# A change to a kernel

A Trainium2 kernel in raw Bass. Each change is traced through the code before it is run; then its result is given, and at the end why.

## The inputs

From the reference program:

~~~python
kernel_name = 'mk_adj_resnorm_d4_adj_r2_ae16e1'
~~~

The reference program's inputs, by name, type and shape:

~~~text
x: float32 [16, 512, 128]
adj: float32 [512, 512]
L0_gnn_alpha_train: float32 [512]
L0_gnn_w: float32 [128, 128]
L0_gnn_d: float32 [128]
L0_gnn_fc_in_w: float32 [128, 128]
L0_gnn_fc_in_b: float32 [128]
L1_gnn_W1: float32 [256, 128]
L1_gnn_b1: float32 [256]
L1_gnn_g1: float32 [256]
L1_gnn_be1: float32 [256]
L1_gnn_W2: float32 [128, 256]
L1_gnn_b2: float32 [128]
L1_gnn_g2: float32 [128]
L1_gnn_be2: float32 [128]
L2_gnn_W: float32 [128, 384]
L3_gnn_W: float32 [128, 128]
L3_gnn_a: float32 [256, 1]
~~~

## The kernel

This version passes the check below. Parts that the changes do not touch are left out, as marked.

~~~python
from contextlib import ExitStack
from math import factorial
import concourse.bass as bass
from concourse import mybir
F32 = mybir.dt.float32
F32R = mybir.dt.float32r
BF16 = mybir.dt.bfloat16
ALU = mybir.AluOpType
ACT = mybir.ActivationFunctionType
AX = mybir.AxisListType
P = 128
B, N, D = 16, 512, 128
NT = N // P
STEPS = 8
DT = 1.0 / STEPS
BABY = 3
H, HD = 4, D // 4
CH = 256 // P
EPS = 1e-5
MASKED = -1.0e30
CREDIT = 2
SLOPE = 0.2
def after(b, per, k=None):
    return (b + CREDIT) * per + (per if k is None else k)
def hold(eng, gate):
    eng.sem_inc(gate, 1)
# ... lines 27 to 34 left out
def setup_constants(nc, ctx, m, ins, bank):
    def sb(name, shape, dt=F32):
        return ctx.enter_context(nc.sbuf_tensor(name, shape, dt))
    m.X = sb("X", [P, B, NT, D])
    m.ident = sb("ident", [P, P])
    m.identb = sb("identb", [P, P], BF16)
    m.neg_half = sb("neg_half", [P, 16])
    m.mask_ij = sb("mask_ij", [P, NT, N], BF16)
    m.mask_ji = sb("mask_ji", [P, NT, N], BF16)
    m.ah_at = nc.sbuf_base
    m.AhT = [sb("AhT_hi", [P, NT, N], F32R), sb("AhT_lo", [P, NT, N], F32R)]
def pairs(eng, steps, depth, step, first=0, last=None, loop_to=None):
    def alive(s):
        return [0 <= s - k < steps for k in range(depth)]
    lead = (depth - 1) + (depth - 1) % 2
    lead = max(lead, first - first % 2)
    for s in range(first, lead):
        step(s, s % 2, alive(s), s // 2)
    loop_to = steps if loop_to is None else loop_to
    with eng.Fori(lead // 2, loop_to // 2) as r:
        for parity in range(2):
            step(r * 2 + parity, parity, [True] * depth, r)
    for s in range(loop_to, steps + depth - 1 if last is None else last + 1):
        step(s, s % 2, alive(s), s // 2)
def tile_of(X, b, t):
    return X[:, bass.ds(b, 1), t].rearrange("p a d -> p (a d)")
def batch_of(X, b):
    return X[:, bass.ds(b, 1)].rearrange("p a t d -> p (a t) d")
def batch_flat(X, b):
    return X[:, bass.ds(b, 1)].rearrange("p a t d -> p (a t d)")
class Norm:
    def __init__(self, nc, ctx, m, name):
        self.m = m
        self.stats = [ctx.enter_context(nc.sbuf_tensor(f"{name}_stats{k}", [P, 4, 6], F32)) for k in range(2)]
        self.aggr = [ctx.enter_context(nc.sbuf_tensor(f"{name}_aggr{k}", [P, 4, 2], F32)) for k in range(2)]
        self.rstd = [ctx.enter_context(nc.sbuf_tensor(f"{name}_rstd{k}", [P, 4], F32)) for k in range(2)]
        self.shift = [ctx.enter_context(nc.sbuf_tensor(f"{name}_shift{k}", [P, 4], F32)) for k in range(2)]
        self.s_shift = ctx.enter_context(nc.semaphore(f"{name}_shifted"))
        self.gate = ctx.enter_context(nc.semaphore(f"{name}_gate"))
        self.s_stats, self.s_aggr, self.s_eps, self.s_rstd, self.s_x = (
            ctx.enter_context(nc.semaphore(f"{name}_{x}")) for x in ("stats", "aggr", "eps", "rstd", "x"))
    def credit_dve(self, dve, per=1):
        dve.sem_inc(self.s_stats, 4 * CREDIT * per)
        dve.sem_inc(self.s_aggr, 4 * CREDIT * per)
    def credit_apply(self, eng, per=1):
        eng.sem_inc(self.s_x, 4 * CREDIT * per)
    def credit_pool(self, pool, per=1):
        pool.sem_inc(self.s_eps, CREDIT * per)
        pool.sem_inc(self.s_rstd, CREDIT * per)
    def statistics(self, dve, i, parity, r):
        dve.wait_ge(self.s_eps, i - 1)
        for k in range(4):
            dve.bn_stats(self.stats[parity][:, k], r[:, k]).then_inc(self.s_stats, 1)
    def aggregate(self, dve, i, parity):
        dve.wait_ge(self.s_stats, i * 4 + 4)
        hold(dve, self.gate)
        for k in range(4):
            dve.bn_aggr(self.aggr[parity][:, k], self.stats[parity][:, k]).then_inc(self.s_aggr, 1)
    def root(self, pool, i, parity):
        rstd = self.rstd[parity]
        pool.wait_ge(self.s_aggr, i * 4 + 4)
        pool.wait_ge(self.s_x, (i - 1) * 4)
        hold(pool, self.gate)
        pool.tensor_scalar(rstd[:], self.aggr[parity][:, :, 1], EPS, 1.0, ALU.add, ALU.mult).then_inc(self.s_eps, 1)
        pool.wait_ge(self.s_eps, i + 1)
        pool.tensor_tensor(rstd[:], rstd[:], self.m.neg_half[:, 0:4], ALU.pow).then_inc(self.s_rstd, 1)
    def root_and_shift(self, pool, i, parity):
        rstd, shift = self.rstd[parity], self.shift[parity]
        pool.wait_ge(self.s_aggr, i * 4 + 4)
        pool.wait_ge(self.s_x, (i - 1) * 4)
        hold(pool, self.gate)
        pool.tensor_scalar(rstd[:], self.aggr[parity][:, :, 1], EPS, 1.0, ALU.add, ALU.mult).then_inc(self.s_shift, 1)
        pool.tensor_scalar(shift[:], self.aggr[parity][:, :, 0], -1.0, 1.0, ALU.mult, ALU.mult).then_inc(self.s_eps, 1)
        pool.wait_ge(self.s_shift, (i - CREDIT) * 2 + 1)
        pool.wait_ge(self.s_eps, i + 1)
        pool.tensor_tensor(rstd[:], rstd[:], self.m.neg_half[:, 0:4], ALU.pow).then_inc(self.s_shift, 1)
        pool.wait_ge(self.s_shift, (i - CREDIT) * 2 + 2)
        pool.tensor_tensor(shift[:], shift[:], rstd[:], ALU.mult).then_inc(self.s_rstd, 1)
    def apply_act(self, act, i, parity, r, out):
        act.wait_ge(self.s_rstd, i + 1)
        hold(act, self.gate)
        for k in range(4):
            act.activation(out(k), r[:, k], ACT.Identity, scale=self.rstd[parity][:, k:k + 1],
                           bias=self.shift[parity][:, k:k + 1]).then_inc(self.s_x, 1)
    def apply(self, eng, i, parity, r, out):
        eng.wait_ge(self.s_rstd, i + 1)
        hold(eng, self.gate)
        for k in range(4):
            eng.tensor_scalar(out(k), r[:, k], self.aggr[parity][:, k, 0:1], self.rstd[parity][:, k:k + 1],
                              ALU.subtract, ALU.mult).then_inc(self.s_x, 1)
def layer0(nc, m, ins, bank, L1):
    GB = 2
    groups = B // GB
    with ExitStack() as own:
        def sb(name, shape, dt=F32):
            return own.enter_context(nc.sbuf_tensor(name, shape, dt))
        sems = []
        def sem(name):
            sems.append(nc.alloc_semaphore("l0_" + name))
            return sems[-1]
# ... lines 135 to 143 left out
        G = [sb(f"G{k}", [P, BABY, NT, GB * D]) for k in range(2)]
# ... lines 145 to 147 left out
        norm = Norm(nc, own, m, "n0")
# ... lines 149 to 179 left out
        Y = sb("Y", [P, 2, NT])
# ... lines 181 to 211 left out
        gate = sem("gate")
# ... lines 213 to 251 left out
        LAST = {
# ... lines 253 to 273 left out
        def _(sp):
# ... lines 275 to 284 left out
            with sp.Fori(1, groups) as g:
                for bb in range(GB):
# ... lines 287 to 291 left out
                    sp.dma_start(Xf[bb][:], batch_of(m.X, b)).then_inc(x_st[bb], 16)
# ... lines 293 to 298 left out
            sp.dma_start(L1.w1[:], ins["L1_gnn_W1"].rearrange("(c p) d -> p c d", p=P)).then_inc(la_w_in, 16)
            sp.dma_start(flat(L1.w2[:]), ins["L1_gnn_W2"]).then_inc(la_w_in, 16)
            sp.wait_ge(g_ps, after(B - 1, NT))
            with nc.allow_non_contiguous_dma(reason="256 words once"):
                sp.dma_start(L1.a3[:], ins["L3_gnn_a"].rearrange("(k p) a -> p (k a)", p=P)).then_inc(a3_in, 16)
            with nc.allow_non_contiguous_dma(reason="a few hundred words once"):
                for k, n in enumerate(("b1", "g1", "be1")):
                    sp.dma_start(L1.par1[:, k], ins[f"L1_gnn_{n}"].rearrange("(c p) -> p c", p=P)).then_inc(la_par_in, 16)
                for k, n in enumerate(("b2", "g2", "be2")):
                    sp.dma_start(L1.par2[:, k], ins[f"L1_gnn_{n}"].rearrange("(p a) -> p a", a=1)).then_inc(la_par_in, 16)
# ... lines 309 to 315 left out
        def _(act):
# ... lines 317 to 339 left out
            def batch_high(b, par, nth):
                act.wait_ge(la_a_ps, after(b - 2, 1))
                act.wait_ge(norm.s_x, (nth + 1 + CREDIT) * 8)
                hold(act, gate)
                act.copy(flat(Xa[par][0][:]), batch_flat(m.X, b)).then_inc(la_x_hi, 1)
# ... lines 345 to 348 left out
            def hidden_out(b, par):
                act.wait_ge(la_par_in, 6 * 16)
                for c in range(CH):
                    act.wait_ge(la_h_ps, after(b, CH, c + 1))
                    act.activation(Hb[:, bass.ds(b, 1), c].rearrange("p a n -> p (a n)"),
                                   bank[2 + 2 * par + c][:], ACT.Identity,
                                   bias=L1.par1[:, 0, c:c + 1]).then_inc(la_h_sb, 1)
# ... lines 356 to 358 left out
            def step(s, par, alive, nth):
                for what, k in order_of(s, "ACT"):
# ... lines 361 to 371 left out
                    elif what == "z":
                        t = k % NT
                        if k < NT:
                            act.wait_ge(g_sb, after(s * GB - 1, NT, t + 1))
                            act.wait_ge(h_ps, after(s - 2, 2 * NT))
                            act.copy(z[0][:, t], G[1 - par][:, 2, t]).then_inc(z_hi, 1)
# ... lines 378 to 442 left out
        def _(pool):
# ... lines 444 to 448 left out
            pool.memset(m.neg_half[:], -0.5).then_inc(pool_c, 1)
# ... lines 450 to 456 left out
            def x_low(k, b):
                pool.wait_ge(x_hi, after(b, 1))
                pool.tensor_tensor(flat(Xr[k][1][:]), flat(Xf[k][:]), flat(Xr[k][0][:].bitcast(F32)),
                                   ALU.subtract).then_inc(x_lo, 1)
            def batch_low(b, par):
                pool.wait_ge(la_x_hi, after(b, 1))
                pool.tensor_tensor(flat(Xa[par][1][:]), batch_flat(m.X, b), flat(Xa[par][0][:].bitcast(F32)),
                                   ALU.subtract).then_inc(la_x_lo, 1)
            x_low(0, 0)
            for t in range(2):
                pool.wait_ge(p_Lh, t + 1)
                pool.tensor_tensor(Lr[1][:, t], L[:, t], Lr[0][:, t].bitcast(F32), ALU.subtract).then_inc(p_Ll, 1)
            x_low(1, 1)
            def step(s, par, alive, nth):
                if isinstance(s, int) and s == 0:
                    pool.wait_ge(c_Y1, NT)
                    for t in range(NT):
                        pool.tensor_scalar(dY[:, t], m.ident[:], Y[:, 0, t:t + 1], 1.0, ALU.mult, ALU.mult).then_inc(p_dY, 1)
# ... lines 475 to 488 left out
                if isinstance(s, int) and s == 1:
                    pool.wait_ge(v_deg, 2)
                    pool.wait_ge(pool_c, 4)
                    pool.tensor_tensor(dinv[:], deg[:, 2], m.neg_half[:, 0:NT], ALU.pow).then_inc(p_dinv, 1)
# ... lines 493 to 495 left out
            pool.wait_ge(norm.s_x, (groups + CREDIT) * 8)
# ... lines 497 to 510 left out
        def _(dve):
# ... lines 512 to 524 left out
            dve.tensor_scalar(col[:, 3, :], ea[:], 1.0, None, ALU.add).then_inc(v_col, 1)
# ... lines 526 to 528 left out
            dve.tensor_scalar(c_c, col[:, 4, :], DT / 2, None, ALU.mult).then_inc(v_col, 1)
            dve.wait_ge(v_col, 3)
            dve.tensor_scalar(c_d, c_c, -1.0, 1.0 - DT, ALU.mult, ALU.add).then_inc(v_col, 1)
            dve.wait_ge(v_col, 4)
            for t in range(NT + 1):
                if t < NT:
                    dve.wait_ge(a_in[t], 16)
                    dve.tensor_scalar(L[:, t], A[:, t], c_c[:, t:t + 1], None, ALU.mult).then_inc(v_Ls, 1)
                if t:
                    s = slice(t * P - P, t * P)
                    dve.wait_ge(v_Ls, t)
                    dve.scalar_tensor_tensor(out=L[:, t - 1, s], in0=m.ident[:], scalar=c_d[:, t - 1:t],
                                             in1=L[:, t - 1, s], op0=ALU.mult, op1=ALU.add).then_inc(v_L, 1)
# ... lines 542 to 544 left out
            dve.tensor_scalar(d_col[:], d_col[:], DT, None, ALU.mult).then_inc(v_dc, 1)
            def low(mat, q, high_done, done):
                dve.wait_ge(high_done, q + 1)
                dve.tensor_tensor(mat[1][:, q], psum_h[q % 2][:], mat[0][:, q].bitcast(F32), ALU.subtract).then_inc(done, 1)
            def aggregate_low(b, par):
                dve.wait_ge(la_a_hi, after(b, 1))
                dve.tensor_tensor(agT[par][1][:], bank[par][:], agT[par][0][:].bitcast(F32), ALU.subtract).then_inc(la_a_lo, 1)
            c_view = cB[:].rearrange("p (g i) d -> p g i d", i=BABY)
            def step(s, par, alive, nth):
                for what, k in order_of(s, "DVE"):
                    if what in STAGE and not alive[STAGE[what]]:
                        continue
                    if what == "y":
                        bb, i = divmod(k, BABY)
                        dve.wait_ge(y_hi, after(s * GB + bb, BABY, i + 1))
                        dve.tensor_tensor(yT[bb][i][1][:], psum_y[i][:], yT[bb][i][0][:].bitcast(F32),
                                          ALU.subtract).then_inc(y_lo, 1)
                    elif what == "g":
# ... lines 563 to 567 left out
                        dve.tensor_tensor(G[par][:, :, t, bb * D:bb * D + D],
                                          psum_g[t % 2][:, 0:BABY * D].rearrange("p (g d) -> p g d", g=BABY),
                                          bias[:, t], ALU.add).then_inc(g_sb, 1)
                    elif what == "z":
                        t = k % NT
                        dve.wait_ge(z_hi, after(s - 1, 2 * NT, k + 1))
                        dve.tensor_tensor(z[1][:, t], G[1 - par][:, 2, t] if k < NT else zf[:, t],
                                          z[0][:, t].bitcast(F32), ALU.subtract).then_inc(z_lo, 1)
                    elif what == "p":
                        t = k % NT
                        dve.wait_ge(h_ps, after(s - 1, 2 * NT, k + 1))
                        if k < NT:
                            dve.wait_ge(norm.s_x, after(s - 2, 8))
                        else:
                            dve.wait_ge(z_lo, after(s - 1, 2 * NT, k + 1))
                        dve.tensor_tensor(zf[:, t], psum_h[k % 2][:, 0:GB * D],
                                          G[1 - par][:, 1 if k < NT else 0, t], ALU.add).then_inc(h_sb, 1)
# ... lines 585 to 595 left out
                    elif what == "#l":
                        dve.wait_ge(c_LT, k + 1)
                        dve.tensor_tensor(LT[1][:, k], LT_BANKS[k][:], LT[0][:, k].bitcast(F32), ALU.subtract).then_inc(v_LT, 1)
                    elif what == "#k":
                        dve.wait_ge(p_Lh, k + 1)
                        dve.tensor_tensor(Lr[1][:, k], L[:, k], Lr[0][:, k].bitcast(F32), ALU.subtract).then_inc(v_Ll, 1)
                    elif what == "#R":
                        dve.wait_ge(t_R, k)
                        for n, f in enumerate(RV_SCALES[k]):
                            dve.tensor_scalar(RV[:, RV_FIRST[k] + n], bank[7][:, n * D:n * D + D], f, None,
                                              ALU.mult).then_inc(v_R, 1)
                    elif what == "#P" and k < 8:
# ... lines 608 to 610 left out
                        dve.scalar_tensor_tensor(out=flat(Pf[:, 0:k + 1]), in0=flat(RV[:, 8 - k:9]),
                                                 scalar=DT * factorial(k), in1=flat(Pf[:, 0:k + 1]),
                                                 op0=ALU.mult, op1=ALU.add).then_inc(v_P, 1)
                    elif what == "#P" and k == 8:
                        dve.wait_ge(v_P, 8)
                        dve.wait_ge(pool_c, 13)
                        dve.tensor_tensor(Pf[:], Pf[:], coef[:].rearrange("p (j a) -> p j a", a=1).broadcast_to([P, 9, D]),
                                          ALU.mult).then_inc(v_P, 1)
                        dve.wait_ge(v_P, 9)
                        dve.tensor_tensor(Pf[:, 0], Pf[:, 0], m.ident[:], ALU.add).then_inc(v_Ph, 1)
                    elif what == "#P":
                        dve.wait_ge(v_Ph, 1)
                        dve.wait_ge(c_Ph, 1)
                        dve.tensor_tensor(flat(Pj[1][:]), flat(Pf[:]), flat(Pj[0][:].bitcast(F32)),
                                          ALU.subtract).then_inc(v_Pl, 1)
# ... lines 626 to 629 left out
                    elif what == "#m":
                        dve.wait_ge(c_AT, k + 1)
                        dve.tensor_scalar(m.mask_ji[:, k], T_BANK[:], 0.0, MASKED, ALU.is_equal,
                                          ALU.mult).then_inc(v_mji, 1)
# ... lines 634 to 640 left out
                    elif what == "#b":
                        if k == 1:
                            dve.wait_ge(c_cB, 3)
                            dve.wait_ge(pool_c, 13)
                            dve.tensor_tensor(cB[:], cB[:], coef[:].rearrange("p (j a) -> p j a", a=1).broadcast_to([P, 9, D]),
                                              ALU.mult).then_inc(v_cs, 1)
# ... lines 647 to 651 left out
                        for t in range(NT):
                            dve.scalar_tensor_tensor(out=bias[:, t], in0=c_view[:, :, k], scalar=Y[:, k - 1, t:t + 1],
                                                     in1=c_view[:, :, 0] if k == 1 else bias[:, t],
                                                     op0=ALU.mult, op1=ALU.add).then_inc(v_bias, 1)
                        if k == 2:
                            dve.wait_ge(v_bias, 2 * NT)
                    elif what == "#i":
                        dve.tensor_scalar(flat(m.mask_ij[:]), flat(A[:]), 0.0, MASKED, ALU.is_equal, ALU.mult).then_inc(v_mij, 1)
# ... lines 660 to 664 left out
                    elif what == "#G":
# ... lines 666 to 668 left out
                        dve.tensor_tensor(deg[:, 1], deg[:, 0], diag[:], ALU.subtract).then_inc(v_deg, 1)
                        dve.wait_ge(v_deg, 1)
                        dve.scalar_tensor_tensor(out=deg[:, 2], in0=deg[:, 1], scalar=1.0, in1=deg[:, 3], op0=ALU.add,
                                                 op1=ALU.add).then_inc(v_deg, 1)
                    elif what == "#a":
                        aggregate_low(k, k % 2)
                    elif what == "#w":
# ... lines 676 to 681 left out
                        dve.tensor_copy(L1.W3T[:], bank[7][:, 0:D]).then_inc(wt_c, 1)
# ... lines 683 to 685 left out
                    elif what == "#v":
                        dve.wait_ge(wa_ps, 1)
                        for n, (col, f) in enumerate(((0, 1.0), (1, 1.0 - SLOPE), (1, SLOPE))):
                            dve.tensor_scalar(m.WX[:, D + n:D + n + 1], bank[7][:, col:col + 1], f, None, ALU.mult).then_inc(wa_c, 1)
                    elif what == "#D":
                        dve.wait_ge(t_AT, NT)
                        dve.wait_ge(v_mij, 1)
                        for t in range(NT):
                            s_ = slice(t * P, t * P + P)
                            dve.tensor_tensor(A[:, t, s_], A[:, t, s_], m.ident[:], ALU.add).then_inc(v_As, 1)
                        dve.wait_ge(v_As, NT)
                        dve.wait_ge(p_dinv, 1)
                        for t in range(NT):
                            dve.tensor_scalar(A[:, t], A[:, t], dinv[:, t:t + 1], None, ALU.mult).then_inc(v_As, 1)
                    elif what == "#A":
                        dve.wait_ge(c_Ah, k + 1)
                        dve.scalar_tensor_tensor(out=m.AhT[1][:, k], in0=T_BANK[:], scalar=dinv[:, k:k + 1],
                                                 in1=m.AhT[0][:, k].bitcast(F32), op0=ALU.mult,
                                                 op1=ALU.subtract).then_inc(v_Ah, 1)
# ... lines 705 to 721 left out
        def _(pe):
# ... lines 723 to 745 left out
            def step(s, par, alive, nth):
                for what, k in order_of(s, "PE"):
# ... lines 748 to 844 left out
                    elif what == "#v":
                        pe.wait_ge(wt_c, 1)
                        pe.wait_ge(a3_in, 16)
                        pe.matmul(bank[7][:, 0:2], L1.W3T[:], L1.a3[:], start=True, stop=True).then_inc(wa_ps, 1)
# ... lines 849 to 856 left out
            def aggregate(b, par):
                if isinstance(b, int) and b == 0:
                    pe.wait_ge(v_Ah, NT)
                pe.wait_ge(la_x_lo, after(b, 1))
                pe.wait_ge(la_a_lo, after(b - 2, 1))
                for k in range(NT):
                    last = three_pass(pe, bank[par][:], [h[:, k] for h in Xa[par]],
                                      [h[:, k] for h in m.AhT], start=(k == 0), stop=(k == NT - 1))
                last.then_inc(la_a_ps, 1)
# ... lines 866 to 885 left out
def split(dve, high, low, src, s_high, n_high, s_low):
    dve.tensor_copy(high, src).then_inc(s_high, 1)
    dve.wait_ge(s_high, n_high)
    return dve.tensor_tensor(low, src, high.bitcast(F32), ALU.subtract).then_inc(s_low, 1)
class Layer1:
    def __init__(self, nc, m):
        self.first = nc.sbuf_base
        self.at = nc.sbuf_base
        def at(name, shape, dt=F32):
# ... lines 895 to 928 left out
def layer1_rest(nc, ctx, m, bank, L1, spent):
    with ExitStack() as own:
        def sb(name, shape):
            return own.enter_context(nc.sbuf_tensor(name, shape, F32))
        def sem(name):
            return own.enter_context(nc.semaphore(name))
        sb("layer1_kept", [P, (L1.kept - L1.first) // 4])
        mv, ve, ms = sb("bn1_mv", [P, CH, 2]), sb("bn1_ve", [P, CH]), sb("bn1_ms", [P, CH])
        hf = [sb(f"hf{k}", [P, CH, N]) for k in range(2)]
        agg, eps, root, out = sem("bn1_agg"), sem("bn1_eps"), sem("bn1_root"), sem("bn1_out")
        relu = sem("relu")
        o_ps, o_sb, o_st = (sem(f"o_{x}") for x in ("in_psum", "out", "stats"))
        Hb, W2T, O, st2, par1, par2, aff1 = L1.Hb, L1.W2T, m.O, L1.st2, L1.par1, L1.par2, L1.aff1
        block = own.enter_context(nc.Block())
        @block.gpsimd
        def _(pool):
            for c in range(CH):
                pool.wait_ge(agg, c + 1)
                pool.tensor_scalar(ve[:, c:c + 1], mv[:, c, 1:2], EPS, 1.0, ALU.add, ALU.mult).then_inc(eps, 1)
                pool.wait_ge(eps, c + 1)
                pool.tensor_tensor(ve[:, c:c + 1], ve[:, c:c + 1], m.neg_half[:, 0:1], ALU.pow).then_inc(root, 1)
            pool.wait_ge(root, CH)
            nc.clear_and_free_semaphores(spent)
        @block.scalar
        def _(act):
# ... lines 954 to 963 left out
            pairs(act, B, 1, step, first=2)
        @block.vector
        def _(dve):
            for c in range(CH):
                dve.bn_aggr(mv[:, c], L1.st1[:, c].rearrange("p b s -> p (b s)")).then_inc(agg, 1)
            dve.sem_inc(o_sb, CREDIT)
            for c in range(CH):
                one = slice(c, c + 1)
                dve.wait_ge(root, c + 1)
                dve.tensor_tensor(aff1[:, 0, one], ve[:, one], par1[:, 1, one], ALU.mult).then_inc(out, 1)
                dve.wait_ge(out, 3 * c + 1)
                dve.tensor_tensor(ms[:, one], mv[:, c, 0:1], aff1[:, 0, one], ALU.mult).then_inc(out, 1)
                dve.wait_ge(out, 3 * c + 2)
                dve.tensor_tensor(aff1[:, 1, one], par1[:, 2, one], ms[:, one], ALU.subtract).then_inc(out, 1)
            def step(s, par, alive, nth):
# ... lines 979 to 983 left out
                if alive[0]:
                    dve.wait_ge(o_ps, after(s, 1))
                    dve.tensor_scalar(O[:, bass.ds(s, 1)].rearrange("p a n -> p (a n)"), bank[par][:],
                                      par2[:, 0, 0:1], None, ALU.add).then_inc(o_sb, 1)
            pairs(dve, B, 2, step)
        @block.tensor
        def _(pe):
# ... lines 991 to 997 left out
            pairs(pe, B, 1, step)
def staged(text):
    return [(word.split(":")[0], int(word.split(":")[1])) for word in text.split()]
def layer3(nc, own, m, bank, out, rl1_at, ready):
    at = [172352]
    def sb(name, shape, dt=F32):
        return own.enter_context(nc.sbuf_tensor(name, shape, dt))
    def over(name, shape, dt=F32):
        words = 1
        for n in shape[1:]:
            words *= n
        t = nc.alloc_sbuf_tensor_at(name, shape, dt, offset=at[0])
        at[0] += -(-words * (2 if dt == BF16 else 4) // 32) * 32
        return t
    def sem(name):
        return own.enter_context(nc.semaphore("c_" + name))
    WX, wB = m.WX, m.wB
    Xf = [over(f"Xc{k}", [P, NT, D]) for k in range(2)]
    xT = [over(f"xTc{k}", [P, N]) for k in range(2)]
    Wh = [over(f"Wh{k}", [P, NT, D + 4]) for k in range(2)]
    xTr = over("xTr3", [P, N], F32R)
    junk = [over(f"junk3{k}", [P, N], BF16) for k in range(2)]
    dg = [over(f"dg{k}", [P, NT, P], BF16) for k in range(2)]
    r = [over(f"rc{k}", [P, NT, D]) for k in range(2)]
    onesb = over("onesb", [P, P], BF16)
    rl = [over("rl0", [P, NT, N]), nc.alloc_sbuf_tensor_at("rl1", [P, NT, N], F32, offset=rl1_at)]
# ... lines 1024 to 1029 stand in the diff
    FROM = slice(1, D + 4)
    S1, S2_REST, S2_SLOPE = D + 1, D + 2, D + 3
    const = sem("const")
    x_f = sem("x_copied")
    x_ps = sem("x_turned"); x_c = sem("xT_out"); x_hi = sem("xT_high")
    wh_ps = sem("Wh_in_psum"); wh_c = sem("Wh_out")
    s2_ps = sem("s2_rows"); s1_ps = sem("s1_rows")
    s_mx = sem("row_max")
    e_m = sem("max_terms")
    d_g = sem("diagonals")
    relu = sem("relu")
    r_ps = sem("mask_and_rows"); e_s = sem("e_summed")
    ex = sem("exp_done"); av = sem("values")
# ... lines 1043 to 1055 stand in the diff
        return bank[4] if is_batch(b, 0) else bank[0]
    def s2_bank(b):
        return bank[5] if is_batch(b, 0) else bank[2]
    def half(b, k):
        return bank[4 + k] if is_batch(b, 0) else bank[0] if k else bank[3]
    def s1_bank(b):
        return bank[4] if is_batch(b, 0) else bank[1]
    def in_order(item, items):
        def step(s, par, alive, nth):
            for name, st in items:
                if alive[st]:
                    item(name, s - st, (par + st) % 2, nth + (par - st) // 2)
        return step
    third = Memory()
    def sync(sp):
        for k in range(2):
            sp.sem_inc(stored[k], 16)
        def step(s, par, alive, nth):
            if alive[0]:
                sp.wait_ge(norm.s_x, after(s, 4))
                hold(sp, gate)
                sp.dma_start(out[bass.ds(s, 1)].rearrange("a (t p) d -> p (a t) d", p=P),
                             r[par][:]).then_inc(stored[par], 16)
        pairs(sp, LAST - 1, 1, step)
        step(LAST - 1, 0, [True], LAST // 2)
        sp.wait_ge(last_x, 2)
        sp.dma_start(half_of_out(0), r[1][:, 0:2]).then_inc(stored[1], 16)
        sp.wait_ge(last_stored, 16)
        for k in range(2):
            sp.wait_ge(stored[k], 16 + 16 * (B // 2))
    def half_of_out(h):
        return out[LAST:LAST + 1].rearrange("a (t p) d -> p (a t) d", p=P)[:, 2 * h:2 * h + 2]
    def act_last_store(act):
        act.wait_ge(last_x, 4)
        act.dma_start(half_of_out(1), r[1][:, 2:4]).then_inc(last_stored, 16)
    def pool_constants(pool):
# ... lines 1092 to 1097 stand in the diff
    def pool_copy(pool, s, par, first=False):
        pool.wait_ge(x_ps, after(s - 2, 1))
        pool.wait_ge(ready["X"], after(s, 4))
        if not first:
            pool.wait_ge(norm.s_x, after(s - 4, 4))
        hold(pool, gate)
        pool.tensor_copy(flat(Xf[par][:]), batch_flat(m.X, s)).then_inc(x_f, 1)
    def pool_last_root(pool):
        rstd, aggr = norm.rstd[1], norm.aggr[1]
# ... lines 1107 to 1123 stand in the diff
    def pool_rest(pool):
        def step(s, par, alive, nth):
            if alive[0]:
                pool_copy(pool, s, par)
            pool_norm(pool, s - 3, 1 - par, s if alive[0] else B - 1)
        pairs(pool, B, 4, step, first=4)
    def act_credits(act):
        act.sem_inc(x_c, CREDIT)
        act.sem_inc(x_hi, CREDIT)
# ... lines 1133 to 1136 left out
    def act_items(act):
        def item(name, b, par, nth):
            what, k = name[0], int(name[1]) if name[-1].isdigit() else 0
            if name == "XR":
# ... lines 1141 to 1143 left out
            elif what == "X":
# ... lines 1145 to 1160 left out
            elif what == "G":
# ... lines 1162 to 1170 left out
        return item
    def act_last(act, item):
        item("L3", LAST, 1, LAST // 2)
        item("E0", LAST, 1, LAST // 2)
        for k in range(2, NT):
            act.wait_ge(e_s, after(LAST, NT, k + 1))
            act.activation(pr[1][:, k], pr[1][:, k], ACT.Exp).then_inc(ex, 1)
        act_last_store(act)
    def dve_credits(dve):
# ... lines 1180 to 1184 left out
        norm.credit_dve(dve)
    def dve_items(dve):
        def item(name, b, par, nth):
            what, k = name[0], int(name[1]) if name[-1].isdigit() else 0
            if what == "m":
                dve.wait_ge(s2_ps, after(b, 1))
                dve.wait_ge(s_mx, after(b, NT, k - 1))
                hold(dve, gate)
                dve.tensor_tensor_reduce(out=junk[k % 2][:], in0=s2_bank(b)[:], in1=m.mask_ij[:, k],
                                         scale=1.0, scalar=3.0 * MASKED, op0=ALU.add, op1=ALU.max,
                                         accum_out=mx[par][:, k:k + 1]).then_inc(s_mx, 1)
            elif what == "e":
# ... lines 1197 to 1200 left out
                dve.scalar_tensor_tensor(out=pr[par][:, k], in0=bank[4 + k % 2][:],
                                         scalar=Wh[par][:, k, S2_SLOPE:S2_SLOPE + 1], in1=rl[par][:, k],
                                         op0=ALU.add, op1=ALU.add).then_inc(e_s, 1)
            elif name == "c0":
                dve.wait_ge(s_mx, after(b, NT))
                dve.wait_ge(wh_c, after(b, 2))
                dve.scalar_tensor_tensor(out=em[par][:, 0], in0=Wh[par][:, :, S1], scalar=SLOPE - 1.0, in1=mx[par][:],
                                         op0=ALU.mult, op1=ALU.subtract).then_inc(e_m, 1)
            elif name == "c1":
                dve.wait_ge(e_m, after(b, 2, 1))
                dve.wait_ge(d_g, after(b - 2, NT))
                dve.scalar_tensor_tensor(out=em[par][:, 1], in0=mx[par][:], scalar=-SLOPE, in1=em[par][:, 0],
                                         op0=ALU.mult, op1=ALU.min).then_inc(e_m, 1)
# ... lines 1214 to 1219 left out
            elif what == "r":
                h, t = divmod(k, 2)
                if t == 0:
                    dve.wait_ge(rcp, after(b, 2, h + 1))
                    dve.wait_ge(stored[par], (nth + 1) * 16)
                dve.scalar_tensor_tensor(out=r[par][:, k], in0=out_bank[h][:, t * (D + 2) + 1:t * (D + 2) + D + 1],
                                         scalar=rec[par][:, k:k + 1], in1=tile_of(m.X, b, k),
                                         op0=ALU.mult, op1=ALU.add).then_inc(res, 1)
# ... lines 1228 to 1235 stand in the diff
            for name in (f"d{h}", f"r{2 * h}", f"r{2 * h + 1}"):
                item(name, LAST, 1, LAST // 2)
            dve.wait_ge(res, after(LAST, NT, 2 * h + 2))
            for k in range(2 * h, 2 * h + 2):
                dve.bn_stats(norm.stats[1][:, k], r[1][:, k]).then_inc(norm.s_stats, 1)
            dve.wait_ge(norm.s_stats, after(LAST, 4, 2 * h + 2))
            hold(dve, gate)
            for k in range(2 * h, 2 * h + 2):
                dve.bn_aggr(norm.aggr[1][:, k], norm.stats[1][:, k]).then_inc(norm.s_aggr, 1)
        norm.apply(dve, LAST - 1 + CREDIT, 0, r[0], lambda k: r[0][:, k])
        for h in range(2):
            dve.wait_ge(last_rstd, h + 1)
            hold(dve, gate)
            for k in range(2 * h, 2 * h + 2):
                dve.tensor_scalar(r[1][:, k], r[1][:, k], norm.aggr[1][:, k, 0:1], norm.rstd[1][:, k:k + 1],
                                  ALU.subtract, ALU.mult).then_inc(last_x, 1)
# ... lines 1252 to 1257 left out
    def pe_items(pe):
        def item(name, b, par, nth):
            what, k = name[0], int(name[1]) if name[-1].isdigit() else 0
            if what == "x":
# ... lines 1262 to 1264 left out
                if is_batch(b, 1):
                    pe.wait_ge(*ready["first two"])
# ... lines 1267 to 1295 left out
            elif what == "a":
                h, t = divmod(k, 2)
                one_by_one = isinstance(b, int) and b == LAST
# ... lines 1299 to 1303 left out
                for j in range(NT):
                    if one_by_one and j >= 2:
                        pe.wait_ge(ex, after(LAST, 2, j))
# ... lines 1307 to 1319 left out
        return item
    third.sync, third.pool_constants, third.pool_copy, third.pool_norm = sync, pool_constants, pool_copy, pool_norm
    third.pool_rest, third.act_credits, third.dve_credits, third.pe_credits = pool_rest, act_credits, dve_credits, pe_credits
    third.act_items, third.dve_items, third.pe_items = act_items, dve_items, pe_items
    third.act_last, third.dve_last = act_last, dve_last
    third.in_order, third.const = in_order, const
    third.pe_order, third.act_order, third.dve_order = PE_ORDER, ACT_ORDER, DVE_ORDER
    return third
def layers2_3(nc, m, bank, wide, out, L1):
# ... lines 1329 to 1331 left out
    with ExitStack() as own:
        def sb(name, shape, dt=F32):
            return own.enter_context(nc.sbuf_tensor(name, shape, dt))
        def sem(name):
            return own.enter_context(nc.semaphore(name))
# ... lines 1337 to 1359 left out
        norm = Norm(nc, own, m, "n2")
# ... lines 1361 to 1375 left out
        gate = sem("gate")
        agg = sem("bn2_aggregated"); root = sem("bn2_root"); aff = sem("bn2_factors")
        STACKED = 3 * 16
        third = layer3(nc, own, m, bank, out, qkT_at,
# ... lines 1380 to 1384 left out
        ACT_ORDER = staged("E0:5 E1:5 Y:2 qh:3 E2:5 E3:5 f:6 vc:4 kh:3 N:0 E4:5 E5:5 e:6 xc:2 nr:4 E6:5 E7:5 y:7 xh:2")
        DVE_ORDER = staged("ql:3 b:7 u3:4 kl:3 u0:3 R:0 c1:6 u1:3 B:0 c2:6 u2:3")
# ... lines 1387 to 1402 left out
        def run(eng, items, act_on, last=None):
# ... lines 1404 to 1409 left out
        def tail(text, items, second, third_item):
            backs = dict(items)
            for word in text.split():
                name, b = word.split(".")
                b = int(b)
                if name[0] == "3":
                    third_item(name[1:], b, b % 2, b // 2)
                else:
                    s = b + backs[name]
                    second(name, b, b % 2, s, [0 <= s - k < B for k in range(8)])
# ... lines 1420 to 1444 left out
        def _(pool):
# ... lines 1446 to 1451 left out
            pool.tensor_scalar(m.bn2[:, 2:3], m.bn2[:, 1:2], EPS, 1.0, ALU.add, ALU.mult).then_inc(root, 1)
            pool.wait_ge(root, 1)
            pool.tensor_tensor(m.bn2[:, 2:3], m.bn2[:, 2:3], m.neg_half[:, 0:1], ALU.pow).then_inc(root, 1)
            def work(name, b, bp, s, alive):
# ... lines 1456 to 1459 left out
                elif name == "X":
                    pool.wait_ge(norm1.s_x, after(b, 4))
                    hold(pool, gate)
                    pool.tensor_copy(batch_flat(m.X, b), flat(Xf[bp][:])).then_inc(x_f, 1)
                elif name == "xl":
                    pool.wait_ge(x_hi, after(b, 1))
                    pool.wait_ge(k_ps, after(b - 1, 1))
                    pool.tensor_tensor(xTr[1][:], xT[bp][:], xTr[0][:].bitcast(F32), ALU.subtract).then_inc(x_lo, 1)
                elif name[0] == "S":
# ... lines 1469 to 1471 left out
                    pool.tensor_tensor(flat(half_sum[h][:]), flat(prob[bp][h][:, 0:2]), flat(prob[bp][h][:, 2:4]),
                                       ALU.add).then_inc(h_sum, 1)
                elif name == "r":
                    pool.wait_ge(o_n, after(b, 1))
                    pool.wait_ge(x_f, after(b, 1))
                    hold(pool, gate)
                    pool.tensor_tensor(flat(r[:]), flat(r[:]), batch_flat(m.X, b), ALU.add).then_inc(o_r, 1)
            run(pool, POOL_ORDER, work, last=18)
            third.pool_constants(pool)
            third.pool_copy(pool, 0, 0, first=True)
            tail("g2.12 S0.14 S1.14 S2.14 r.13 S3.14", POOL_ORDER, work, None)
            third.pool_copy(pool, 1, 1, first=True)
            tail("g2.13 S0.15 S1.15 S2.15 S3.15 r.14 g2.14", POOL_ORDER, work, None)
            third.pool_copy(pool, 2, 0, first=True)
            third.pool_copy(pool, 3, 1, first=True)
            tail("r.15 g2.15", POOL_ORDER, work, None)
            third.pool_norm(pool, 0, 0, 3)
            third.pool_rest(pool)
        @block.scalar
        def _(act):
            third.act_credits(act)
# ... lines 1493 to 1495 left out
            for n in (norm1, norm):
# ... lines 1497 to 1502 left out
            def work(name, b, bp, s, alive):
                if name == "N":
                    act.wait_ge(b_ps, after(b - 1, 1))
                    hold(act, gate)
# ... lines 1507 to 1510 left out
                elif name == "y":
                    norm.apply_act(act, b + CREDIT, bp, r, lambda k: tile_of(m.X, b, k))
# ... lines 1513 to 1548 left out
                    act.activation(neg_row[:], ring["n"][0:TILES, 0:P], ACT.Copy, scale=-1.0).then_inc(n_row, 1)
                elif name == "e":
                    act.wait_ge(dn, after(b, 2))
                    act.wait_ge(d_ps, after(b - 1, 1))
                    act.copy(denT[:], ring["D0"][:]).then_inc(d_c, 1)
                elif name == "f":
                    act.wait_ge(av, after(b, NT))
                    act.wait_ge(o_ps, after(b - 1, 1))
                    act.copy(oT[:], ring["V0"][:]).then_inc(o_c, 1)
# ... lines 1558 to 1566 stand in the diff
            dve.bn_aggr(m.bn2[:, 0:2], L1.st2[:, 0].rearrange("p b s -> p (b s)")).then_inc(agg, 1)
            third.dve_credits(dve)
            dve.wait_ge(root, 2)
            dve.tensor_tensor(m.aff2[:, 0], m.bn2[:, 2:3], L1.par2[:, 1], ALU.mult).then_inc(aff, 1)
            dve.wait_ge(aff, 1)
            dve.tensor_tensor(m.bn2[:, 3:4], m.bn2[:, 0:1], m.aff2[:, 0], ALU.mult).then_inc(aff, 1)
            dve.wait_ge(aff, 2)
            dve.tensor_tensor(m.aff2[:, 1], L1.par2[:, 2], m.bn2[:, 3:4], ALU.subtract).then_inc(aff, 1)
            for s in (res1, q_lo, k_lo, rcp, o_n):
# ... lines 1576 to 1578 left out
            norm.credit_dve(dve)
            def work(name, b, bp, s, alive):
                if name == "R":
# ... lines 1582 to 1584 left out
                    hold(dve, gate)
                    dve.tensor_tensor(flat(Xf[bp][:]), ring["T"][:], batch_flat(m.X, b), ALU.add).then_inc(res1, 1)
                elif name == "B":
                    dve.wait_ge(res1, after(b, 1))
                    norm1.statistics(dve, b + CREDIT, bp, Xf[bp])
                    norm1.aggregate(dve, b + CREDIT, bp)
                elif name == "ql":
                    dve.wait_ge(q_hi, after(b, 1))
                    dve.tensor_tensor(qkT[bp][:, Q_LO], ring["q"][:], qkT[bp][:, Q_HI].bitcast(F32),
                                      ALU.subtract).then_inc(q_lo, 1)
                elif name == "kl":
                    dve.wait_ge(k_hi, after(b, 1))
                    dve.tensor_tensor(qkT[bp][:, K_LO], ring["k"][:], qkT[bp][:, K_HI].bitcast(F32),
                                      ALU.subtract).then_inc(k_lo, 1)
                elif name[0] == "u":
                    i = int(name[1])
                    for h in range(H):
# ... lines 1602 to 1607 left out
                        hold(dve, gate)
                        dve.tensor_tensor_reduce(out=junk[h % 2][:], in0=ROWS[h][:], in1=m.mask_ij[:, i],
                                                 scale=1.0, scalar=3.0 * MASKED, op0=ALU.add, op1=ALU.max,
                                                 accum_out=mx[bp][:, col:col + 1]).then_inc(s_mx, 1)
                elif name == "c1":
# ... lines 1613 to 1617 left out
                elif name == "c2":
                    dve.wait_ge(o_ps, after(b, 1))
                    dve.wait_ge(rcp, after(b, 1))
                    dve.wait_ge(norm.s_x, after(b - 1, 4))
                    dve.tensor_tensor(r[:].rearrange("p t (h d) -> p t h d", h=H),
                                      ring["o"][:].rearrange("p (t h d) -> p t h d", h=H, d=HD),
                                      rec[:].broadcast_to([P, NT, H, HD]), ALU.mult).then_inc(o_n, 1)
                elif name == "b":
                    dve.wait_ge(o_r, after(b, 1))
                    norm.statistics(dve, b + CREDIT, bp, r)
                    norm.aggregate(dve, b + CREDIT, bp)
# ... lines 1629 to 1636 stand in the diff
            third.pe_credits(pe)
            for s in (b_ps, x_ps, q_ps, k_ps, v_ps, n_ps, o_ps, d_ps):
                pe.sem_inc(s, CREDIT)
            pe.sem_inc(s_ps, CREDIT * TILES)
            pe.sem_inc(t_ps, CREDIT * H)
            pe.sem_inc(dn, CREDIT * 2)
            pe.sem_inc(av, CREDIT * NT)
            def wait_for_bank(s, alive, item):
                was = [True] * len(alive) if not isinstance(s, int) else [0 <= s - 1 - k < B for k in range(len(alive))]
                turns = [(s - 1, was, i) for i in RING] + [(s, alive, i) for i in RING]
                at = [name for name, _ in RING].index(item)
                for then, live, (name, back) in turns[at + len(RING) - 1::-1]:
                    if live[back] and ring[name] is ring[item]:
# ... lines 1650 to 1652 left out
            def work(name, b, bp, s, alive):
# ... lines 1654 to 1656 left out
            def product(name, b, bp, s, alive):
# ... lines 1658 to 1665 left out
                elif name == "x":
                    pe.wait_ge(norm1.s_x, after(b, 4))
# ... lines 1668 to 1716 left out
                elif name[0] == "D":
# ... lines 1718 to 1720 left out
                    for h in range(H):
                        last = pe.matmul(ring["D0"][h * HD:(h + 1) * HD, :], ones[:], half_sum[h][:, k],
                                         start=(k == 0), stop=(k == 1), skip_group_check=True)
                    last.then_inc(dn, 1)
                elif name[0] == "V":
# ... lines 1726 to 1729 left out
                    for h in range(H):
                        c = slice(h * HD, (h + 1) * HD)
                        last = pe.matmul(ring["V0"][c, :], v[bp][:, k, c], prob[bp][h][:, k],
# ... lines 1733 to 1737 left out
                        last = pe.transpose(out[:, t * P:t * P + P], oT[:, t * P:t * P + P], m.ident[:])
                    last.then_inc(o_ps, 1)
                elif name == "d":
                    pe.wait_ge(d_c, after(b, 1))
                    for t in range(NT):
                        last = pe.transpose(out[:, t * P:t * P + P], denT[:, t * P:t * P + P], m.ident[:])
                    last.then_inc(d_ps, 1)
            run(pe, PE_ORDER, work, last=18)
# ... lines 1746 to 1752 stand in the diff
    with ExitStack() as ctx:
        wide = [ctx.enter_context(nc.psum_tensor(f"wide{k}", [P, 1024], F32)) for k in range(2)]
        bank = [w[:, k * 512:k * 512 + 512] for w in wide for k in range(2)]
        bank += [ctx.enter_context(nc.psum_tensor(f"bank{k}", [P, 512], F32))[:] for k in range(4, 8)]
        m = Memory()
        setup_constants(nc, ctx, m, ins, bank)
        L1 = Layer1(nc, m)
        spent = layer0(nc, m, ins, bank, L1)
        with ExitStack() as second:
            layer1_rest(nc, second, m, bank, L1, spent)
            layers2_3(nc, m, bank, wide, out, L1)
# ... lines 1764 to 1780 left out
~~~

## The check

Each version is built for the chip and then run in the instruction-level simulator with its race detector on. The run must end, and the outputs must be finite and agree with the reference within bounds. A version can fail by a data race, a semaphore race, a deadlock, NaN or inf, wrong values, a read of memory that it has not written, or a refusal by the build. The simulator fills memory that was never written with NaN and refuses most reads of bytes that still belong to an earlier tile.

## Change 1, to the kernel above

~~~diff
--- before.py
+++ after.py
@@ -1024,6 +1024,7 @@
     mx = [over(f"mx3{k}", [P, NT]) for k in range(2)]
     em = [over(f"em{k}", [P, 2, NT]) for k in range(2)]
     rec = [over(f"rec3{k}", [P, NT]) for k in range(2)]
+    terms = [over(f"terms3{k}", [P, 4, NT]) for k in range(2)]
     at[0] = 205120
     pr = [over(f"pr{k}", [P, NT, N]) for k in range(2)]
     norm = Norm(nc, own, m, "n3")
@@ -1043,13 +1044,15 @@
     rcp = sem("reciprocal")
     res = sem("residual")
     stored = [sem(f"stored{k}") for k in range(2)]
+    s_joined = sem("halves_joined")
     last_eps, last_rstd, last_x, last_stored = (sem(f"last_{x}") for x in ("eps", "rstd", "applied", "stored"))
     gate = sem("gate")
     LAST = B - 1
+    JOINED = 7
     out_bank = [bank[6], bank[7]]
     PE_ORDER = staged("w0:1 q2:2 w1:1 q3:2 a3:3 i:1 x:0 a0:2 j:0 a1:2 q0:1 q1:1 a2:2")
     ACT_ORDER = staged("L3:2 E0:2 W0:1 W1:1 E1:2 XR:0 G:1 L0:1 L1:1 X:0 L2:1")
-    DVE_ORDER = staged("m0:0 m1:0 d0:2 e0:1 e1:1 r0:2 m2:0 e2:1 e3:1 m3:0 r1:2 d1:2 c0:0 c1:0 r2:2 r3:2 b:2 B:2")
+    DVE_ORDER = staged("m0:0 m1:0 d0:2 e0:1 e1:1 r0:2 m2:0 e2:1 e3:1 m3:0 r1:2 d1:2 c0:0 c1:0 r2:2 r3:2 b:2")
     def is_batch(b, n):
         return isinstance(b, int) and b == n
     def x_bank(b):
@@ -1092,6 +1095,7 @@
         pool.sem_inc(x_f, CREDIT)
         norm.credit_pool(pool)
         norm.credit_apply(pool)
+        pool.sem_inc(s_joined, CREDIT * JOINED)
         pool.wait_ge(*ready["O"])
         for n, ap in enumerate((onesb[:], Wh[0][:, :, 0:1], Wh[1][:, :, 0:1])):
             pool.memset(ap, 1.0).then_inc(const, 1)
@@ -1107,17 +1111,39 @@
         pool.wait_ge(norm.s_x, after(LAST - 2, 4))
         for h in range(2):
             two = slice(2 * h, 2 * h + 2)
-            pool.wait_ge(norm.s_aggr, after(LAST, 4, 2 * h + 2))
+            pool.wait_ge(norm.s_aggr, CREDIT * 4 + 2 * h + 2)
             hold(pool, gate)
             pool.tensor_scalar(rstd[:, two], aggr[:, two, 1], EPS, 1.0, ALU.add, ALU.mult).then_inc(last_eps, 1)
             pool.wait_ge(last_eps, h + 1)
             pool.tensor_tensor(rstd[:, two], rstd[:, two], m.neg_half[:, 0:2], ALU.pow).then_inc(last_rstd, 1)
+    def pool_root(pool, b, par):
+        stats, aggr, rstd, w = norm.stats[par], norm.aggr[par], norm.rstd[par], terms[par]
+        means, sums = (stats[:, :, 1], stats[:, :, 4]), (stats[:, :, 2], stats[:, :, 5])
+        pool.wait_ge(norm.s_stats, after(b, 4))
+        pool.wait_ge(norm.s_x, after(b - 2, 4))
+        hold(pool, gate)
+        pool.tensor_tensor(w[:, 0], means[0], means[1], ALU.subtract).then_inc(s_joined, 1)
+        pool.tensor_tensor(w[:, 1], means[0], means[1], ALU.add).then_inc(s_joined, 1)
+        pool.tensor_tensor(w[:, 2], sums[0], sums[1], ALU.add).then_inc(s_joined, 1)
+        pool.wait_ge(s_joined, after(b, JOINED, 1))
+        pool.tensor_tensor(w[:, 3], w[:, 0], w[:, 0], ALU.mult).then_inc(s_joined, 1)
+        pool.wait_ge(s_joined, after(b, JOINED, 3))
+        hold(pool, gate)
+        pool.tensor_scalar(aggr[:, :, 0], w[:, 1], 0.5, 1.0, ALU.mult, ALU.mult).then_inc(s_joined, 1)
+        pool.tensor_scalar(w[:, 2], w[:, 2], 1.0 / D, EPS, ALU.mult, ALU.add).then_inc(s_joined, 1)
+        pool.wait_ge(s_joined, after(b, JOINED, 4))
+        hold(pool, gate)
+        pool.tensor_scalar(w[:, 3], w[:, 3], 0.25, 1.0, ALU.mult, ALU.mult).then_inc(s_joined, 1)
+        pool.wait_ge(s_joined, after(b, JOINED, 7))
+        pool.tensor_tensor(rstd[:], w[:, 2], w[:, 3], ALU.add).then_inc(norm.s_eps, 1)
+        pool.wait_ge(norm.s_eps, after(b, 1))
+        pool.tensor_tensor(rstd[:], rstd[:], m.neg_half[:, 0:NT], ALU.pow).then_inc(norm.s_rstd, 1)
     def pool_norm(pool, b, par, copied):
         pool.wait_ge(x_f, after(copied, 1))
         if isinstance(b, int) and b == LAST:
             pool_last_root(pool)
             return
-        norm.root(pool, b + CREDIT, par)
+        pool_root(pool, b, par)
         if isinstance(b, int) and b == LAST - 1:
             return
         norm.apply(pool, b + CREDIT, par, r[par], lambda k: r[par][:, k])
@@ -1228,8 +1254,6 @@
             elif what == "b":
                 dve.wait_ge(res, after(b, NT))
                 norm.statistics(dve, b + CREDIT, par, r[par])
-            elif what == "B":
-                norm.aggregate(dve, b + CREDIT, par)
         return item
     def dve_last(dve, item):
         for h in range(2):
@@ -1558,9 +1582,11 @@
             run(act, ACT_ORDER, work, last=18)
             item = third.act_items(act)
             tail("E0.14 E1.14 E2.14 E3.14 f.13 vc.15 E4.14 E5.14 e.13 nr.15 E6.14 E7.14 3XR.0 3X.0 y.12 E0.15 E1.15 3W0.0 "
-                 "E2.15 E3.15 f.14 3W1.0 e.14 y.13 E4.15 E5.15 E6.15 E7.15 3G.0 3L0.0 3L1.0 3XR.1 3L2.0 3L3.0 3X.1 f.15 e.15 "
-                 "3E0.0 3W0.1 3W1.1 y.14 3E1.0 3XR.2 3G.1 3L0.1 3L1.1 3X.2 3L2.1 y.15", ACT_ORDER, work, item)
-            pairs(act, B, 4, third.in_order(item, third.act_order), last=B, first=3)
+                 "E2.15 E3.15 f.14 3W1.0 e.14 E4.15 E5.15 y.13 E6.15 E7.15 3G.0 3L0.0 3L1.0 3XR.1 3L2.0 3L3.0 3X.1 f.15 e.15 "
+                 "3E0.0 3W0.1 3W1.1 3E1.0 3XR.2 y.14 3G.1 3L0.1 3L1.1 3X.2 3L2.1", ACT_ORDER, work, item)
+            third.in_order(item, third.act_order)(3, 1, [True] * 4, 1)
+            tail("y.15", ACT_ORDER, work, item)
+            pairs(act, B, 4, third.in_order(item, third.act_order), last=B, first=4)
             third.act_last(act, item)
         @block.vector
         def _(dve):
@@ -1629,8 +1655,10 @@
             run(dve, DVE_ORDER, work, last=18)
             item = third.dve_items(dve)
             tail("b.12 u3.15 c1.13 c2.13 3m0.0 3m1.0 3m2.0 3m3.0 b.13 3c0.0 3c1.0 c1.14 c2.14 b.14 3e0.0 3e1.0 "
-                 "3m0.1 3m1.1 3e2.0 3e3.0 c1.15 c2.15 3m2.1 3m3.1 3c0.1 3c1.1 b.15", DVE_ORDER, work, item)
-            pairs(dve, B, 3, third.in_order(item, third.dve_order), last=B, first=2)
+                 "3m0.1 3m1.1 3e2.0 3e3.0 c1.15 3m2.1 3m3.1 3c0.1 3c1.1 c2.15", DVE_ORDER, work, item)
+            third.in_order(item, third.dve_order)(2, 0, [True] * 3, 1)
+            tail("b.15", DVE_ORDER, work, item)
+            pairs(dve, B, 3, third.in_order(item, third.dve_order), last=B, first=3)
             third.dve_last(dve, item)
         @block.tensor
         def _(pe):
@@ -1746,7 +1774,7 @@
             item = third.pe_items(pe)
             pe.wait_ge(third.const, 3)
             tail("v.15 t2.14 D0.13 D1.13 n.15 t3.14 3x.0 d.13 o.13 t0.15 3j.0 V0.14 V1.14 t1.15 3w0.0 V2.14 V3.14 3w1.0 D0.14 D1.14 "
-                 "t2.15 3i.0 t3.15 d.14 o.14 3x.1 V0.15 V1.15 V2.15 V3.15 3j.1 D0.15 D1.15 3q0.0 3q1.0 d.15 3w0.1 3q2.0 "
+                 "t2.15 3i.0 d.14 o.14 t3.15 3x.1 V0.15 V1.15 V2.15 V3.15 3j.1 D0.15 D1.15 3q0.0 3q1.0 d.15 3w0.1 3q2.0 "
                  "3w1.1 3q3.0 o.15 3i.1 3x.2 3a0.0 3j.2 3a1.0 3q0.1 3q1.1 3a2.0", PE_ORDER, work, item)
             pairs(pe, B, 4, third.in_order(item, third.pe_order), first=3)
 def build(nc, ins, out):
~~~

### Trace

1. The hunks, in order.
- `terms3{k}`: two F32 tiles [P,4,4] placed by `over` before `at[0] = 205120`.
- New semaphore `s_joined`, `JOINED = 7`; `B:2` leaves the layer-3 `DVE_ORDER`.
- `pool_constants`: credit of 14 on `s_joined`.
- `pool_last_root`: the wait on `norm.s_aggr` becomes `CREDIT * 4 + 2 * h + 2`.
- `pool_root` is new and replaces `norm.root`: reads `stats`, writes `terms`, `aggr[:, :, 0]`, `rstd`.
- DVE item `"B"` removed.
- ACT tail: `y.13`, `y.14`, `y.15` later; step 3 by hand; then `pairs(..., 4, ..., first=4)`.
- DVE tail: `c2.15` later; step 2 by hand; `b.15`; then `pairs(..., 3, ..., first=3)`.
- PE tail: `d.14 o.14` before `t3.15`.

2. Does `terms` fit? From 172352: Xc 4096, xTc 4096, Wh 4224, xTr3 2048, junk 2048, dg 2048, rc 4096, onesb 256, rl0 8192, mx 64, em 64, rec 64 make 31296, so `terms` covers 203648 to 203776. That lies under 205120, and 172352 + 32768 is exactly 205120, the size of a [P,16,512] F32 `O`. `pool.wait_ge(*ready["O"])` precedes Pool's use. Space closes.

3. Is the arithmetic right? With halves of 64, variance is (M2a+M2b)/128 + (difference of means)²/4. `w[:, 2]` gets `1.0 / D` and EPS, `w[:, 3]` gets 0.25, the mean gets 0.5. The field layout of `bn_stats` is not stated by the Trainium skill; the name `sums` fits count times variance. All operands are SBUF, so Pool may touch them.

4. Are the waits inside `pool_root` deep enough? For b=0 `after(0,7,1)` is 15: credit 14 plus the first op, which wrote `w[:,0]`. 17 covers `w[:,1]` and `w[:,2]`; 18 covers the square; 21 covers both scaled terms and the mean. Each op works on its own partitions, so no other Q7 core's data is read. Closed.

5. Removed `aggregate` took `wait_ge(self.s_stats, ...)` with it. Pool now has `pool.wait_ge(norm.s_stats, after(b, 4))`, which covers both the read of stats and the in-place overwrite of `r`. Reuse of stats: DVE waits `s_eps >= i - 1`, which is b+1, or batch b-2's `rstd` add, issued after the stats reads were waited for.

6. `dve_last` writes `stats[1]` with no `s_eps` wait, while Pool read it for batch 13. Its `r0` item waits `stored[1] >= 8 * 16 = 128`; credit 16 plus seven stores (1,3,...,13) gives 128, so batch 13 was applied and stored. The hazard is ordered by that line.

7. `s_aggr` for the last batch: credit 8, then two `bn_aggr` per half give 10 and 12, equal to the new wait values. `norm.apply` for batch 14 waits `s_rstd >= 17`: credit 2 plus 15. Balanced.

8. ACT `pairs` with depth 4: lead = 3 + 1 = 4. Old `first=3` ran `range(3, 4)`, step 3, then `Fori(2, 8)`. Now step 3 is by hand with parity 1 and nth 1, and `first=4` gives lead 4 and an empty prefix. Each step runs once.

9. DVE `pairs` with depth 3. `lead = (depth - 1) + (depth - 1) % 2` is 2 + 0 = 2. Then `lead = max(lead, first - first % 2)`. Old: `first=2`, lead 2, prefix empty, `Fori(1, 8)` runs steps 2,3,...,15. New: `first=3`, 3 - 1 = 2, lead 2 again; `range(3, 2)` is empty and `Fori(1, 8)` still opens with `step(r * 2 + 0)` = step 2. Does anything skip it? `step` gets `[True] * depth` in the loop, and `in_order` tests only `alive[st]`. So `third.in_order(...)(2, 0, [True] * 3, 1)` runs step 2 by hand, and the loop runs step 2 again.

10. What the repeat does. Step 2 holds m0..m3 and c0,c1 of batch 2; e0..e3 of batch 1; d, r and b of batch 0. Its printed waits, among them `s2_ps >= after(2,1)`, `s_mx >= after(2,4,k-1)`, `wh_c`, `stored[0] >= 16` and `s_eps >= 1`, are for values already reached. None blocks the second run.

11. Follow batch 0's residual. First run: `r0`..`r3` write `r[0]`, `b` raises `s_stats` to 12, which is `after(0, 4)`. Pool then runs `pool_norm(pool, 0, 0, 3)`, whose `norm.apply` writes `r[0]` in place and raises `s_x` to 12; SP waits `after(0,4)` = 12 and issues the DMA from `r[par]`. On the second run DVE waits `stored[par] >= (nth + 1) * 16`. At batch 0 nth is 1 + (0-2)//2 = 0, so 16, and the credit alone meets it. DVE writes `r[0]` again while Pool's apply and the output DMA use it, with no wait ordering them.

12. The same in PSUM. m0.2 repeated reads `s2_bank(2)` = `bank[2]`, and e0.1 repeated reads `bank[4]`. PE's next users of those banks can be released by the first run's increments of `s_mx` and `e_s`; the exact PE waits are left out. The Trainium skill on PSUM says that two engines on one bank and quadrant at once are a collision, so this is a second likely race. Counts also run ahead: `s_mx` +4, `e_s` +4, `res` +4, `s_stats` +4, so `s_stats >= after(1, 4)` = 16 is met by the repeated statistics of batch 0, and Pool may read `stats[1]` before batch 1's `bn_stats`.

13. Does it stop sooner by a cycle? `c2.15` waits for `y.14`; `y.14` follows 3XR.2, which needs PE 3x.2 and copy 2, and that copy precedes `r.15`. DVE step 2 needs L3.1 from ACT step 3, which stands before `y.15`. Pool `r.15` needs `c2.15`, which precedes the hand step. No cycle appears there. The ring waits for `d.14`, `o.14` against `t3.15` are left out, as are the guards on `bank[6]` for 3a0.0; nothing is concluded from them.

14. Weighing. The certain fault is the repeated DVE step 2. It adds increments, so it releases waits rather than starving them, and a hang is unlikely. Unordered accesses to `r[0]`, to `stats`, and to the PSUM banks should be met at once by the race detector, before wrong values reach an output. A semaphore race is less likely, since the excess increments come from the same in-order engine. The forecast is a data race.

Verdict before the run: it fails with a data race (chance of passing: 4 in 100).

### Result

The version failed with a data race.

~~~text
PsumBankConflict: PSUM bank conflict (core 0): DVE READ(wide1) and the earlier PE WRITE(wide1) both use PSUM bank 2, partitions 0-31, and nothing orders them: the earlier instruction is PE instruction #4735 and engine DVE is only synchronized with PE instructions through #4725.
Prior Instruction I-10558 :  PE Matmult wait:S[c_row_max]>=20 out=[dt.float32@wide1_set:[[1024, 128], [1, 512]]] in=[dt.float32r@xTr3_4727_set:[[512, 128], [1, 512]], dt.float32r@wB1_81_set:[[128, 128], [1, 128]]] start_tensor_calc=True stop_tensor_calc=True tile_size=(128, 128) tile_position=(0, 0)  update:S[c_s2_rows]++1
Current Instruction I-8325 : DVE TENSOR_TENSOR_REDUCE_ADD_MAX out=[dt.bfloat16@junk30_4728_set:[[512, 128], [1, 512]], dt.float32@mx30_4737_set:[[4, 128], [1, 1]]] in=[dt.float32@wide1_set:[[1024, 128], [1, 512]], dt.bfloat16@mask_ij_set:[[2048, 128], [1, 512]], -3000000000000000300000000000000, 1] isa_opcode=174 verify=True op_name=TENSOR_TENSOR_REDUCE_ADD_MAX rd1_en=True subdim=0 shape=CustomDveShape.TTSS imm2=0.0 row=2 perf_max=0 stateful=False 
~~~

## Trying a fix

Steps 9 and 12 found it. `junk30` and `mx30` mark `m0.2`, run again; its read of `wide1`, `bank[2]`, meets PE #4735, released by `c_row_max` >= 20, which the hand step's `m3.2` already reached. DVE is synchronized through #4725 only. The loop must open at step 4.

~~~diff
--- before.py
+++ after.py
@@ -1659,5 +1659,5 @@
             third.in_order(item, third.dve_order)(2, 0, [True] * 3, 1)
             tail("b.15", DVE_ORDER, work, item)
-            pairs(dve, B, 3, third.in_order(item, third.dve_order), last=B, first=3)
+            pairs(dve, B, 4, third.in_order(item, third.dve_order), last=B, first=3)
             third.dve_last(dve, item)
         @block.tensor
~~~

Depth 4 makes lead 4: the prefix runs step 3 with parity 1 and nth 1, `Fori(2, 8)` runs 4 to 15, and `last=B` leaves step 16. The extra `alive` entry names no DVE item. Every step then runs once, so counts balance again. What remains is the later `c2.15` and the reordered tails, whose bank guards are left out and may hide a second race or a cycle. Chance of passing: 82 in 100.

The patched version passed the check.

The run confirms that with step 3 peeled and the loop opened at step 4 the check passes; the patched version was not run on a chip. The patch cures the fault, adds no wait and keeps every line of the change but the call's depth. The loop loses one turn, that of steps 2 and 3: step 2 runs by hand and step 3 in the prefix. The names `junk30` and `mx30` fit `m2.2` as well as `m0.2`, since both have an even `k`; either one belongs to the repeated step. `pairs` itself is unmended: depth 3 with `first=3` would still repeat step 2.

## Why change 1 failed

The deciding rule stands in `pairs`: the loop opens at step `lead`, the larger of the depth's own lead and `first` rounded down to even. An odd `first` is kept only where the depth's own lead is above it, as at depth 4 with 3, which gives 4. Before the change DVE had `first=2` and no hand step, so step 2 ran once.

The fault can reach a chip: nothing keeps the two accesses apart in time, and the Trainium skill on PSUM says a TensorE write and a VectorE read of one bank and quadrant at once raise `PSUM_COLLISION` and can spoil the read.

The trace in hindsight. The forecast was right. Step 9 decided it, by evaluating `lead` for `first=3` at depth 3. Step 12 named the bank, and the message settles the doubt left there about the PE wait. The space sum of 31296 bytes, the joined counts 15, 17, 18 and 21, and the stored count 128 all recount. Steps 12 and 13 rested partly on left-out PE lines. The races on `r[0]` and `stats` in steps 11 and 12 were not reported, since the run stopped at the PSUM pair; the patched version lacks the repeat that causes them. Its pass also shows that the check finds no cycle or race in the reordered tails.

To carry over. When iterations are peeled off by hand before a helper that unrolls by two, evaluate the helper's start for the new `first`, odd values above all, and list the steps it runs, so that none is run twice.
